# A change to a kernel

A Trainium2 kernel in raw Bass. Each change is traced through the code before it is run; then its result is given, and at the end why.

## The inputs

The reference program's inputs, by name, type and shape:

~~~text
x: float32 [100000, 128]
src: int32 [50000]
dst: int32 [50000]
L0_gnn_W1l: float32 [128, 128]
L0_gnn_b1l: float32 [128]
L0_gnn_W1r: float32 [128, 128]
L0_gnn_W2l: float32 [128, 128]
L0_gnn_b2l: float32 [128]
L0_gnn_W2r: float32 [128, 128]
L1_gnn_W1l: float32 [128, 256]
L1_gnn_b1: float32 [256]
L1_gnn_W1r: float32 [128, 256]
L1_gnn_W2l: float32 [256, 256]
L1_gnn_b2: float32 [256]
L1_gnn_W2r: float32 [256, 256]
L1_gnn_W3l: float32 [256, 128]
L1_gnn_b3: float32 [128]
L1_gnn_W3r: float32 [256, 128]
~~~

## The kernel

This version passes the check below. Parts that the changes do not touch are left out, as marked.

~~~python
from contextlib import ExitStack
import concourse.bass as bass
from concourse import mybir
ALU = mybir.AluOpType
ACT = mybir.ActivationFunctionType
F32 = mybir.dt.float32
F32R = mybir.dt.float32r
I32 = mybir.dt.int32
P = 128
T = 4
GROUP = P * T
EPS = 1e-5
WARM = 34
NOWHERE = 1 << 28
RING = 32
LEAD = 8
BEHIND, AHEAD = 12, 10
class Counter:
    def __init__(self, sem, step=1):
        self.sem, self.step, self.base = sem, step, 0
    def at(self, k):
        return k * self.step + self.base
    def passed(self, k):
        self.base += k * self.step
class Program:
    def __init__(self, nc, ctx, n_nodes, n_edges):
        self.nc, self.ctx, self.N, self.E = nc, ctx, n_nodes, n_edges
        self.groups = -(-n_nodes // GROUP)
        self.etiles = -(-n_edges // P)
        self.slots = self.groups * T
        self.block = max(n for n in range(1, P + 1) if self.slots % n == 0)
        self.names = {}
        self.stage = "all"
    def counter(self, name, step=1):
        if name not in self.names:
            self.names[name] = Counter(self.ctx.enter_context(self.nc.semaphore(name)), step)
        return self.names[name]
    def sb(self, ctx, name, shape, dt=F32):
        return ctx.enter_context(self.nc.sbuf_tensor(f"{name}_{self.stage}", shape, dt))
    def ps(self, ctx, name, shape=(P, 512), dt=F32):
        return ctx.enter_context(self.nc.psum_tensor(f"{name}_{self.stage}", list(shape), dt))
# ... lines 42 to 51 left out
        def _(pool):
            pool.memset(pr.ident[:, :], 0.0).then_inc(s_zero.sem, 1)
            pool.memset(pr.ones[:, :], 1.0).then_inc(s_ones.sem, 1)
            pool.wait_ge(s_zero.sem, 1)
            pool.affine_select(out=pr.ident[:, :], in_=pr.ident[:, :], compare_op=ALU.not_equal, fill=1.0,
                               base=0, pattern=[[-1, P]], channel_multiplier=1).then_inc(s_ident.sem, 1)
            pool.wait_ge(s_ident.sem, 1)
            pool.wait_ge(s_ones.sem, 1)
def edge_tables(pr, src, dst):
    nc, E = pr.nc, pr.E
    J = pr.etiles
    C = -(-E // P)
# ... lines 64 to 72 left out
    rec_dram = nc.dram_tensor("rec_scratch", [P * C], F32, kind="Internal").ap()
    assert 2 * pr.groups >= J + 1, "two edge tiles a group, and one to spare"
    src1, dst1 = src, dst
    RB = -(-2 * pr.groups // P)
    rec_view = rec_dram
    pr.dst_rows = pr.sb(pr.ctx, "dst_rows", [P, RB, P])
    with ExitStack() as c:
# ... lines 80 to 103 left out
        def _(pool):
            pool.iota(pos[:, :], pattern=[[1, C]], base=0, channel_multiplier=C,
                      allow_small_or_imprecise_dtypes=True).then_inc(s_pos.sem, 1)
# ... lines 107 to 110 left out
            def load(to, frm):
                sp.dma_start(to, frm).then_inc(s_load.sem, 16)
                n_loads.append(1)
            def scan_layout(tile, shift):
                lo = 1 if shift < 0 else 0
                if shift < 0:
                    load(tile[0:1, 1:C], dst1[0:C - 1].rearrange("(a n) -> a n", a=1))
                a, b = lo, full
                load(tile[a:b, :], dst1[a * C + shift:b * C + shift].rearrange("(p n) -> p n", n=C))
                left = rest - max(shift, 0)
                load(tile[full:full + 1, 0:left],
                     dst1[full * C + shift:full * C + shift + left].rearrange("(a n) -> a n", a=1))
# ... lines 123 to 138 left out
        N_LOADS = len(n_loads)
        @block.vector
        def _(v):
            def step(ins, k):
                ins.then_inc(s_v.sem, 1)
                v.wait_ge(s_v.sem, k)
# ... lines 145 to 205 left out
K_REC = 19
def window_tables(pr):
    nc, J, G, S = pr.nc, pr.etiles, pr.groups, pr.slots
    WB = pr.block
    B = S // WB
    RB = -(-2 * G // P)
    J2 = 2 * G
    moved = G * GROUP - pr.N
    dst_dram = nc.dram_tensor("dst_scratch", [RB * P, P], F32, kind="Internal").ap()
    slot_dram = nc.dram_tensor("slot_scratch", [S, 2], I32, kind="Internal").ap()
# ... lines 216 to 221 left out
    with ExitStack() as c:
# ... lines 223 to 245 left out
        LAST = 16 + 4 * B
        PER = 4
        @block.gpsimd
        def _(pool):
            pool.iota(pr.iota[:, :], pattern=[[1, P]], base=0, channel_multiplier=0,
                      allow_small_or_imprecise_dtypes=True)
            pool.iota(tile[:, :], pattern=[[WB, B]], base=0, channel_multiplier=1,
                      allow_small_or_imprecise_dtypes=True).then_inc(s_i.sem, 1)
            pool.wait_ge(s_v.sem, LAST)
            pool.wait_ge(s_d.sem, 16)
            for n in range(2 * B):
                pool.indirect_dma_start(got[:, n, :], None, dst_dram,
                                        bass.IndirectOffsetOnAxis(ap=column[:, n:n + 1], axis=0),
                                        bounds_check=RB * P - 1, oob_is_err=False).then_inc(s_g.sem, 16)
        @block.sync
        def _(sp):
            sp.dma_start(dst_dram.rearrange("(b p) q -> p b q", p=P), pr.dst_rows[:, :, :]).then_inc(s_d.sem, 16)
            sp.wait_ge(s_m.sem, 2)
            sp.dma_start(slot_dram.rearrange("(b p) s -> p b s", p=WB), slot[:, :, :]).then_inc(s_s.sem, 16)
            sp.wait_ge(s_s.sem, 16)
            sp.dma_start(pr.t_slot[:, :], slot_dram.rearrange("(a i) s -> a (i s)", a=1)).then_inc(s_s.sem, 16)
            sp.wait_ge(s_s.sem, 32)
# ... lines 268 to 284 left out
            def step(ins):
                steps.append(ins)
                ins.then_inc(s_v.sem, 1)
                v.wait_ge(s_v.sem, len(steps))
# ... lines 289 to 364 left out
        def _(pe):
            for i, cv in enumerate(convs):
                pe.wait_ge(s_in.sem, 64 * (i + 1))
                if i:
                    pe.wait_ge(s_out.sem, 2 * i)
                if cv["turned"]:
                    for m in range(2):
                        pe.transpose(pw[m][:, 0:P], raw[:, m, 0:P], pr.ident[:, :])
                pe.matmul(pbias[:, 0:cv["f_out"]], pr.ones[:, :], brow[0:1, 0:cv["f_out"]], start=True,
                          stop=True).then_inc(s_pe.sem, 1)
# ... lines 375 to 408 left out
def node_base(pr, g):
    return pr.N - GROUP if isinstance(g, int) and g == pr.groups - 1 else g * GROUP
def wait(eng, counter, k):
    if not isinstance(k, int) or k > 0:
        eng.wait_ge(counter.sem, counter.at(k))
def fused_pass(pr, cv):
# ... lines 415 to 418 left out
    h, out, res = cv["h"], cv["out"], cv.get("res")
    norm = res is not None
    ZERO_OP = ALU.max if cv["relu"] else ALU.add
    FUNC = ACT.Relu if cv["relu"] else ACT.Copy
    with ExitStack() as c:
# ... lines 424 to 434 left out
        held = pr.sb(c, "f_held", [1, 1])
        if norm:
            res_in = pr.sb(c, "f_res_in", [P, 2, T, P])
            total = pr.sb(c, "f_total", [P, 2, T, P])
# ... lines 439 to 456 left out
        (s_turned, s_hi, s_lo, s_onehot, s_product, s_copied, s_part, s_sum, s_stats, s_meanvar, s_std, s_rstd,
         s_shift, s_normed, s_index, s_held, s_eturned, s_ehi, s_elo, s_eproduct, s_ringhi, s_ringlo,
         s_eps) = [pr.counter("f_" + x) for x in names]
        s_done, per_group, late = (s_normed, 1, 2) if norm else (s_sum, U, 1)
        block = c.enter_context(nc.Block())
        def steps(eng, step):
            L = LEAD // 2
# ... lines 464 to 472 left out
            for g in range(G - LEAD, G):
                step(g, None, g % 2, g // 2, None)
        def is_last(g):
            return isinstance(g, int) and g == G - 1
        def has(g, back):
            return g is not None and not (isinstance(g, int) and g < back)
        def place(p, a):
            return ((p * 2 + a) % RING) * (2 * fo)
        def view(t, g, width):
            return t[bass.ds(node_base(pr, g), GROUP), 0:width].rearrange("(t p) f -> p t f", p=P)
        @block.sync
        def _(sp):
            def load_rows(g, s):
                wait(sp, s_turned, (g - 1) * kt)
                sp.dma_start(rows_in[:, s, :, :], view(h, g, kt * P)).then_inc(rows_here[s].sem, 16)
            def load_res(g, s):
                wait(sp, s_part, (g - 1) * U)
                sp.dma_start(res_in[:, s, :, :], view(res, g, P)).then_inc(res_here[s].sem, 16)
            def store(g, s):
                wait(sp, s_done, (g + 1) * per_group)
                if is_last(g):
                    wait(sp, stored[1 - s], G // 2)
                sp.dma_start(view(out, g, fo), rows_out[:, s, :, :]).then_inc(stored[s].sem, 16)
            for g in (0, 1):
                load_rows(g, g)
                if norm:
                    load_res(g, g)
            def step(g, s, more):
                if more:
                    load_rows(g + 2, s)
                if has(g, late):
                    store(g - late, (s - late) % 2)
                if more and norm:
                    load_res(g + 2, s)
            for g in (0, 1):
# ... lines 508 to 518 left out
        def _(pool):
            bound = pool.to_reg(pr.N - 1)
            def mark():
                return pool.tensor_tensor(held[:, :], pr.ones[:, 0:1], pr.ones[:, 0:1], ALU.mult)
            def gather(s):
                for a in range(2):
                    pool.indirect_dma_start(e_rows[:, s, a, :], None, h,
                                            bass.IndirectOffsetOnAxis(ap=e_idx[:, s, a:a + 1], axis=0),
                                            bounds_check=bound, oob_is_err=False).then_inc(gathered[s].sem, 16)
            def refill(p, s):
                wait(pool, s_index, p + 1)
                wait(pool, s_held, p - 1)
                mark().then_inc(s_held.sem, 1)
                gather(s)
            def add_residual(g, s, i, u):
                here = slice(u * per, (u + 1) * per)
                if u == 0:
                    wait(pool, res_here[s], i + 1)
                wait(pool, s_copied, g * U + u + 1)
                pool.tensor_tensor(part[:, s, here, :], part[:, s, here, :], res_in[:, s, here, :],
                                   ALU.add).then_inc(s_part.sem, 1)
            def step(g, p, s, i, j):
                if norm and has(g, 1):
                    add_residual(g - 1, 1 - s, i - 1 + s, 1)
                if p is not None and not (isinstance(p, int) and p + 2 >= G):
                    refill(p + 2, s)
                if norm and g is not None:
                    add_residual(g, s, i, 0)
            mark().then_inc(s_held.sem, 1)
# ... lines 548 to 550 left out
            steps(pool, step)
            if norm:
                add_residual(G - 1, 1, G // 2 - 1, 1)
        @block.tensor
        def _(pe):
            def turn_edges(p, s, j):
                wait(pe, gathered[s], j + 1)
                wait(pe, s_elo, p)
                for k in range(kt):
                    for a in range(2):
                        at = (k * 2 + a) * P
                        mm = pe.transpose(e_turned[:, at:at + P], e_rows[:, s, a, k * P:(k + 1) * P], pr.ident[:, :])
                mm.then_inc(s_eturned.sem, 1)
            def turn_nodes(g, s, i):
                wait(pe, rows_here[s], i + 1)
                for k in range(kt):
                    wait(pe, s_lo, g * kt + k - 1)
                    bank = turned[(s * kt + k) % 2]
                    for t in range(T):
                        mm = pe.transpose(bank[:, t * P:(t + 1) * P], rows_in[:, s, t, k * P:(k + 1) * P],
                                          pr.ident[:, :])
                    mm.then_inc(s_turned.sem, 1)
            def warm_up():
                for n in range(WARM):
                    pe.matmul(product[0][:, 0:256], cv["r2"][:, 0, 0, 0:P],
                              cv["r2"][:, 0, :, 0:P], start=True, stop=True)
            def places(g):
                _, at = nc.values_load_multi_w_load_instructions(
                    pr.t_slot[0:1, bass.ds(g * (2 * T), 2 * T)], engines=[mybir.EngineType.PE], min_val=0,
                    max_val=RING - 1, skip_runtime_bounds_check_because="they are numbers modulo RING")
                return at
            def multiply(g, s, at, banks):
                for u in banks:
                    wait(pe, s_onehot, g * U + u + 1)
                    if u == 0:
                        ready = g + LEAD - 1
                        wait(pe, s_lo, (g + 1) * kt)
                        wait(pe, s_ringlo, min(ready, G) if isinstance(g, int) else ready)
                    wait(pe, s_sum, g * U + u - 3)
                    bank = product[s * U + u]
                    if narrow:
                        pe.matmul(bank[:, :], pr.ones_r[:, :], cv["bias2"][:, :, :].rearrange("p a n -> p (a n)"),
                                  start=True, stop=False, skip_group_check=True)
                    for t in range(u * per, (u + 1) * per):
                        to = bank[:, (t % per) * 256:(t % per) * 256 + 256]
                        cols = slice(t * P, (t + 1) * P)
                        for k in range(kt):
                            first = not narrow and k == 0
                            both = cv["r2"][:, k, :, :].rearrange("p a n -> p (a n)")
                            if narrow:
                                pe.matmul(to, t_hi[:, s, k, cols], both, start=False, stop=False,
                                          skip_group_check=True)
                            else:
                                pe.matmul(to, t_hi[:, s, k, cols], cv["r2"][:, k, 0, :], start=first, stop=False)
                                pe.matmul(to, t_hi[:, s, k, cols], cv["r2"][:, k, 1, :], start=False, stop=False)
                            pe.matmul(to[:, 0:fo], t_lo[:, s, k, cols], cv["r2"][:, k, 0, :], start=False,
                                      stop=False, skip_group_check=narrow)
                        for w in range(2):
                            n = 2 * t + w
                            for half in range(1 if narrow else 2):
                                mm = pe.matmul(to, onehot[:, s, n, :],
                                               ring[:, bass.ds(at[n] * (2 * fo) + half * fo, 256)], start=False,
                                               stop=(w == 1 and (narrow or half == 1)), skip_group_check=narrow)
                    mm.then_inc(s_product.sem, 1)
            def project(p, s):
                wait(pe, s_elo, p + 1)
                wait(pe, s_ringlo, p)
                for a in range(2):
                    to = e_product[:, a * fo:(a + 1) * fo]
                    cols = slice(a * P, (a + 1) * P)
                    for k in range(kt):
                        pe.matmul(to, e_hi[:, s, k, cols], cv["l2"][:, k, 0, :], start=(k == 0), stop=False)
                        pe.matmul(to, e_hi[:, s, k, cols], cv["l2"][:, k, 1, :], start=False, stop=False)
                        mm = pe.matmul(to, e_lo[:, s, k, cols], cv["l2"][:, k, 0, :], start=False,
                                       stop=(k == kt - 1))
                mm.then_inc(s_eproduct.sem, 1)
            def step(g, p, s, i, j):
                if g is None and p == LEAD - 1:
                    turn_nodes(0, 0, 0)
                    warm_up()
                if g is not None:
                    at = places(g)
                    if not is_last(g):
                        turn_nodes(g + 1, 1 - s, i + s)
                    multiply(g, s, at, [0])
                if p is not None:
                    project(p, s)
                    if not (isinstance(p, int) and p == G - 1):
                        turn_edges(p + 1, 1 - s, j + s)
                if g is not None:
                    multiply(g, s, at, [1])
            turn_edges(0, 0, 0)
            steps(pe, step)
        @block.scalar
        def _(act):
            def take_numbers(p, s):
                act.activation(e_idx[:, s, :], pr.t_src[:, bass.ds(p * 2, 2)], ACT.Copy).then_inc(s_index.sem, 1)
            def edges_hi(p, s):
                wait(act, s_eturned, p + 1)
                wait(act, s_eproduct, p - 1)
                act.activation(e_hi[:, s, :, :].rearrange("p k n -> p (k n)"), e_turned[:, 0:kt * 2 * P],
                               FUNC).then_inc(s_ehi.sem, 1)
            def nodes_hi(g, s):
                for k in range(kt):
                    wait(act, s_turned, g * kt + k + 1)
                    if k == 0:
                        wait(act, s_product, (g - 1) * U)
                    act.activation(t_hi[:, s, k, :], turned[(s * kt + k) % 2][:, :], FUNC).then_inc(s_hi.sem, 1)
            def copy_half(g, s, u):
                wait(act, s_product, g * U + u + 1)
                wait(act, s_sum, (g - 2) * U + u + 1)
                frm = product[s * U + u][:, :].rearrange("p (t a n) -> p t a n", t=per, a=2)[:, :, 0, :]
                act.activation(part[:, s, u * per:(u + 1) * per, :], frm, ACT.Copy).then_inc(s_copied.sem, 1)
            def ring_hi(p, s):
                wait(act, s_eproduct, p + 1)
                for a in range(2):
                    ins = act.activation(ring[:, bass.ds(place(p, a), fo)], e_product[:, a * fo:(a + 1) * fo],
                                         ACT.Copy, scale=pr.t_rec[:, bass.ds(p * 2 + a, 1)])
                ins.then_inc(s_ringhi.sem, 1)
            def deviation(g, s):
                wait(act, s_meanvar, g + 1)
                act.activation(std[:, s, :], mean_var[:, s, :, 1], ACT.Sqrt, bias=eps[:, :]).then_inc(s_std.sem, 1)
            def normalise(g, s, i):
                wait(act, s_shift, g + 1)
                wait(act, stored[s], i)
                for t in range(T):
                    ins = act.activation(rows_out[:, s, t, :], total[:, s, t, :], ACT.Identity,
                                         scale=rstd[:, s, t:t + 1], bias=shift[:, s, t:t + 1])
                ins.then_inc(s_normed.sem, 1)
            def step(g, p, s, i, j):
                if p is not None:
                    edges_hi(p, s)
                    if not (isinstance(p, int) and p + 2 >= G):
                        take_numbers(p + 2, s)
                if g is None and p == LEAD - 1:
                    nodes_hi(0, 0)
                if narrow and has(g, 1):
                    copy_half(g - 1, 1 - s, 1)
                if g is not None and not is_last(g):
                    nodes_hi(g + 1, 1 - s)
                if norm and has(g, 2):
                    normalise(g - 2, s, i - 1)
                if narrow and g is not None:
                    copy_half(g, s, 0)
                if p is not None:
                    ring_hi(p, s)
                if norm and has(g, 1):
                    deviation(g - 1, 1 - s)
            if norm:
                wait(act, s_eps, 1)
            for p in range(2):
                take_numbers(p, p)
            steps(act, step)
            if narrow:
                copy_half(G - 1, 1, 1)
            if norm:
                normalise(G - 2, 0, G // 2 - 1)
                deviation(G - 1, 1)
                normalise(G - 1, 1, G // 2 - 1)
        @block.vector
        def _(v):
            def edges_lo(p, s):
                wait(v, s_ehi, p + 1)
                v.scalar_tensor_tensor(out=e_lo[:, s, :, :].rearrange("p k n -> p (k n)"),
                                       in0=e_turned[:, 0:kt * 2 * P], scalar=0.0,
                                       in1=e_hi[:, s, :, :].rearrange("p k n -> p (k n)").bitcast(F32),
                                       op0=ZERO_OP, op1=ALU.subtract).then_inc(s_elo.sem, 1)
            def nodes_lo(g, s):
                for k in range(kt):
                    wait(v, s_hi, g * kt + k + 1)
                    v.scalar_tensor_tensor(out=t_lo[:, s, k, :], in0=turned[(s * kt + k) % 2][:, :], scalar=0.0,
                                           in1=t_hi[:, s, k, :].bitcast(F32), op0=ZERO_OP,
                                           op1=ALU.subtract).then_inc(s_lo.sem, 1)
            def compare(g, s, u):
                n0, n = u * T, T
                wait(v, s_product, (g - 2) * U + u + 1)
                v.tensor_tensor(onehot[:, s, n0:n0 + n, :], pr.iota[:, :].unsqueeze(1).to_broadcast([P, n, P]),
                                pr.t_win2[:, bass.ds(g * (2 * T) + n0, n)].unsqueeze(2).to_broadcast([P, n, P]),
                                ALU.is_equal).then_inc(s_onehot.sem, 1)
            def add_up(g, s, i, u):
                n = g * U + u
                here = slice(u * per, (u + 1) * per)
                rows = total if norm else rows_out
                if u == 0 and norm:
                    wait(v, s_normed, g - 1)
                elif u == 0:
                    wait(v, stored[s], i)
                if narrow:
                    wait(v, s_part if norm else s_copied, n + 1)
                    halves = product[s * U + u][:, :].rearrange("p (t a n) -> p t a n", t=per, a=2)
                    v.tensor_tensor(rows[:, s, here, :], halves[:, :, 1, :], part[:, s, here, :],
                                    ALU.add).then_inc(s_sum.sem, 1)
                else:
                    wait(v, s_product, n + 1)
                    frm = product[s * U + u][:, :].rearrange("p (t f) -> p t f", f=fo)
                    v.tensor_tensor(rows[:, s, here, :], frm, cv["bias"][:, :].unsqueeze(1).to_broadcast([P, per, fo]),
                                    ALU.add).then_inc(s_sum.sem, 1)
            def moments(g, s):
                wait(v, s_sum, (g + 1) * U)
                for t in range(T):
                    ins = v.bn_stats(stats[:, s, t, :], total[:, s, t, :])
                ins.then_inc(s_stats.sem, 1)
            def aggregate(g, s):
                wait(v, s_stats, g + 1)
                v.memset(held_v[:, :], 0.0)
                for t in range(T):
                    ins = v.bn_aggr(mean_var[:, s, t, :], stats[:, s, t, :])
                ins.then_inc(s_meanvar.sem, 1)
            def scales(g, s):
                wait(v, s_std, g + 1)
                v.reciprocal(rstd[:, s, :], std[:, s, :]).then_inc(s_rstd.sem, 1)
                wait(v, s_rstd, g + 1)
                v.scalar_tensor_tensor(out=shift[:, s, :], in0=mean_var[:, s, :, 0], scalar=-1.0,
                                       in1=rstd[:, s, :], op0=ALU.mult, op1=ALU.mult).then_inc(s_shift.sem, 1)
            def ring_lo(p, s):
                wait(v, s_ringhi, p + 1)
                for a in range(2):
                    ins = v.scalar_tensor_tensor(out=ring[:, bass.ds(place(p, a) + fo, fo)],
                                                 in0=e_product[:, a * fo:(a + 1) * fo],
                                                 scalar=pr.t_rec[:, bass.ds(p * 2 + a, 1)],
                                                 in1=ring[:, bass.ds(place(p, a), fo)].bitcast(F32),
                                                 op0=ALU.mult, op1=ALU.subtract)
                ins.then_inc(s_ringlo.sem, 1)
            def step(g, p, s, i, j):
                if g is not None and not is_last(g):
                    compare(g + 1, 1 - s, 0)
                if p is not None:
                    edges_lo(p, s)
                if g is None:
                    if p == LEAD - 1:
                        nodes_lo(0, 0)
                        compare(0, 0, 0)
                        compare(0, 0, 1)
                    ring_lo(p, s)
                    return
                if norm and has(g, 2):
                    scales(g - 2, s)
                if not is_last(g):
                    nodes_lo(g + 1, 1 - s)
                    compare(g + 1, 1 - s, 1)
                if has(g, 1):
                    add_up(g - 1, 1 - s, i - 1 + s, 1)
                    if norm:
                        moments(g - 1, 1 - s)
                if norm and has(g, 1):
                    aggregate(g - 1, 1 - s)
                add_up(g, s, i, 0)
                if p is not None:
                    ring_lo(p, s)
            if norm:
                v.memset(eps[:, :], EPS).then_inc(s_eps.sem, 1)
            steps(v, step)
            if norm:
                scales(G - 2, 0)
            add_up(G - 1, 1, G // 2 - 1, 1)
            if norm:
                moments(G - 1, 1)
                aggregate(G - 1, 1)
                scales(G - 1, 1)
    for s in range(2):
        rows_here[s].passed(G // 2)
        stored[s].passed(G // 2)
        gathered[s].passed(G // 2)
        if norm:
            res_here[s].passed(G // 2)
    for q in (s_turned, s_hi, s_lo):
        q.passed(G * kt)
    for q in (s_product, s_sum, s_onehot):
        q.passed(G * U)
    for q in (s_index, s_eturned, s_ehi, s_elo, s_eproduct, s_ringhi, s_ringlo):
        q.passed(G)
    s_held.passed(G - 1)
    if narrow:
        s_copied.passed(G * U)
    if norm:
        s_part.passed(G * U)
        s_eps.passed(1)
        for q in (s_stats, s_meanvar, s_std, s_rstd, s_shift, s_normed):
            q.passed(G)
def dense_pass(pr, cv):
    nc, G = pr.nc, pr.groups
    kt, fo = cv["w"], cv["f_out"]
    U = fo // P
    per = T // U
    h, out, res, relu = cv["h"], cv["out"], cv.get("res"), cv["relu"]
    with ExitStack() as c:
        rows_in = pr.sb(c, "rows_in", [P, 2, T, kt * P])
        res_in = pr.sb(c, "res_in", [P, 2, T, fo]) if res is not None else None
        t_hi = pr.sb(c, "t_hi", [P, 2, kt, GROUP], F32R)
        t_lo = pr.sb(c, "t_lo", [P, 2, kt, GROUP], F32R)
        rows_out = pr.sb(c, "rows_out", [P, 2, T, fo])
        turned = [pr.ps(c, f"turned{i}") for i in range(2)]
        product = [pr.ps(c, f"product{i}") for i in range(4)]
        s_in = [pr.counter(f"rows_in{i}", 16) for i in range(2)]
        s_res = [pr.counter(f"res_in{i}", 16) for i in range(2)]
        s_t, s_hi, s_lo = pr.counter("turned_ready"), pr.counter("hi_ready"), pr.counter("lo_ready")
        s_mm, s_sum, s_out = pr.counter("product_ready"), pr.counter("biased"), pr.counter("rows_ready")
        s_st = [pr.counter(f"stored{i}", 16) for i in range(2)]
        block = c.enter_context(nc.Block())
        def each(eng, body):
            body(0, 0, True)
            body(1, 1, True)
            with eng.Fori(1, G // 2 - 1) as i:
                body(i * 2, 0, False)
                body(i * 2 + 1, 1, False)
            body(G - 2, 0, False)
            body(G - 1, 1, False)
        def view(t, g, width):
            n0 = node_base(pr, g)
            return t[bass.ds(n0, GROUP), 0:width].rearrange("(t p) f -> p t f", p=P)
        def half(g):
            return g // 2 if isinstance(g, int) else g // 2
        @block.sync
        def _(sp):
            def load(g, s, first):
                if not first:
                    sp.wait_ge(s_t.sem, s_t.at((g - 1) * kt))
                sp.dma_start(rows_in[:, s, :, :], view(h, g, kt * P)).then_inc(s_in[s].sem, 16)
                if res is not None:
                    if not first:
                        sp.wait_ge(s_out.sem, s_out.at((g - 1) * U))
                    sp.dma_start(res_in[:, s, :, :], view(res, g, fo)).then_inc(s_res[s].sem, 16)
            def store(g, s):
                sp.wait_ge(s_out.sem, s_out.at((g + 1) * U))
                if isinstance(g, int) and g == G - 1:
                    sp.wait_ge(s_st[1 - s].sem, s_st[1 - s].at(G // 2))
                sp.dma_start(view(out, g, fo), rows_out[:, s, :, :]).then_inc(s_st[s].sem, 16)
            load(0, 0, True)
            load(1, 1, True)
            with sp.Fori(0, G // 2 - 2) as i:
                for s in range(2):
                    store(i * 2 + s, s)
                    load(i * 2 + s + 2, s, False)
            for g in range(G - 4, G - 2):
                store(g, g % 2)
                load(g + 2, g % 2, False)
            store(G - 2, 0)
            store(G - 1, 1)
            for s in range(2):
                sp.wait_ge(s_st[s].sem, s_st[s].at(G // 2))
        def count2(g):
            return g // 2
        @block.tensor
        def _(pe):
            def transposes(g, i, s):
                pe.wait_ge(s_in[s].sem, s_in[s].at(i + 1))
                for k in range(kt):
                    n = g * kt + k
                    bank = (s * kt + k) % 2
                    if not (isinstance(g, int) and n < 2):
                        pe.wait_ge(s_lo.sem, s_lo.at(n - 1))
                    for t in range(T):
                        mm = pe.transpose(turned[bank][:, t * P:(t + 1) * P],
                                          rows_in[:, s, t, k * P:(k + 1) * P], pr.ident[:, :])
                    mm.then_inc(s_t.sem, 1)
            def products(g, i, s):
                pe.wait_ge(s_lo.sem, s_lo.at((g + 1) * kt))
                for u in range(U):
                    n = g * U + u
                    bank = product[(s * U + u) % 4]
                    if not (isinstance(g, int) and g * U + u < 2 * U):
                        pe.wait_ge(s_out.sem, s_out.at(n - 2 * U + 1))
                    for tt in range(per):
                        t = u * per + tt
                        to = bank[:, tt * fo:(tt + 1) * fo]
                        cols = slice(t * P, (t + 1) * P)
                        for k in range(kt):
                            pe.matmul(to, t_hi[:, s, k, cols], cv["r_hi"][:, k, :], start=(k == 0), stop=False)
                            pe.matmul(to, t_hi[:, s, k, cols], cv["r_lo"][:, k, :], start=False, stop=False)
                            mm = pe.matmul(to, t_lo[:, s, k, cols], cv["r_hi"][:, k, :], start=False,
                                           stop=(k == kt - 1))
                    mm.then_inc(s_mm.sem, 1)
            transposes(0, 0, 0)
            def both(g, i, s, more):
                if more:
                    transposes(g + 1, i + s, 1 - s)
                products(g, i, s)
            both(0, 0, 0, True)
            both(1, 0, 1, True)
            with pe.Fori(1, G // 2 - 1) as i:
                both(i * 2, i, 0, True)
                both(i * 2 + 1, i, 1, True)
            both(G - 2, G // 2 - 1, 0, True)
            both(G - 1, G // 2 - 1, 1, False)
        @block.scalar
        def _(act):
            def body(g, s, first):
                for k in range(kt):
                    n = g * kt + k
                    act.wait_ge(s_t.sem, s_t.at(n + 1))
                    if not first and k == 0:
                        act.wait_ge(s_mm.sem, s_mm.at((g - 1) * U))
                    act.activation(t_hi[:, s, k, :], turned[(s * kt + k) % 2][:, :],
                                   ACT.Relu if relu else ACT.Copy).then_inc(s_hi.sem, 1)
            each(act, body)
        @block.vector
        def _(v):
            def halves(g, s):
                for k in range(kt):
                    n = g * kt + k
                    v.wait_ge(s_hi.sem, s_hi.at(n + 1))
                    v.scalar_tensor_tensor(out=t_lo[:, s, k, :], in0=turned[(s * kt + k) % 2][:, :],
                                           scalar=0.0, in1=t_hi[:, s, k, :].bitcast(F32),
                                           op0=ALU.max if relu else ALU.add,
                                           op1=ALU.subtract).then_inc(s_lo.sem, 1)
            def sums(g, i, s, first):
                for u in range(U):
                    n = g * U + u
                    v.wait_ge(s_mm.sem, s_mm.at(n + 1))
                    if u == 0 and not first:
                        v.wait_ge(s_st[s].sem, s_st[s].at(i))
                    to = rows_out[:, s, u * per:(u + 1) * per, :]
                    frm = product[(s * U + u) % 4][:, :].rearrange("p (t f) -> p t f", f=fo)
                    bias = cv["bias"][:, :].unsqueeze(1).to_broadcast([P, per, fo])
                    if res is None:
                        v.tensor_tensor(to, frm, bias, ALU.add).then_inc(s_out.sem, 1)
                    else:
                        v.tensor_tensor(to, frm, bias, ALU.add).then_inc(s_sum.sem, 1)
                        v.wait_ge(s_sum.sem, s_sum.at(n + 1))
                        v.wait_ge(s_res[s].sem, s_res[s].at(i + 1))
                        v.tensor_tensor(to, to, res_in[:, s, u * per:(u + 1) * per, :],
                                        ALU.add).then_inc(s_out.sem, 1)
            halves(0, 0)
            halves(1, 1)
            sums(0, 0, 0, True)
            halves(2, 0)
            sums(1, 0, 1, True)
            with v.Fori(1, G // 2 - 1) as i:
                halves(i * 2 + 1, 1)
                sums(i * 2, i, 0, False)
                halves(i * 2 + 2, 0)
                sums(i * 2 + 1, i, 1, False)
            halves(G - 1, 1)
            sums(G - 2, G // 2 - 1, 0, False)
            sums(G - 1, G // 2 - 1, 1, False)
    for s in range(2):
        s_in[s].passed(G // 2)
        s_st[s].passed(G // 2)
        if res is not None:
            s_res[s].passed(G // 2)
    for q in (s_t, s_hi, s_lo):
        q.passed(G * kt)
    for q in (s_mm, s_out) + ((s_sum,) if res is not None else ()):
        q.passed(G * U)
def edge_pass(pr, cv):
# ... lines 996 to 1017 left out
            def carrier(n):
                pool.wait_ge(s_held.sem, s_held.at(n))
                pool.tensor_tensor(held[:, :], pr.ones[:, 0:1], pr.ones[:, 0:1], ALU.mult).then_inc(s_held.sem, 1)
            bound = pool.to_reg(pr.N - 1)
            pool.tensor_tensor(held[:, :], pr.ones[:, 0:1], pr.ones[:, 0:1], ALU.mult).then_inc(s_held.sem, 1)
            def gather():
                pool.indirect_dma_start(rows[:, :], None, h, bass.IndirectOffsetOnAxis(ap=i_src[:, :], axis=0),
                                        bounds_check=bound, oob_is_err=False).then_inc(s_got.sem, 16)
            def add():
                pool.indirect_dma_start(out, bass.IndirectOffsetOnAxis(ap=i_out[:, :], axis=0), proj[:, :], None,
                                        bounds_check=bound, oob_is_err=False,
                                        compute_op=ALU.add).then_inc(s_add.sem, 16)
# ... lines 1030 to 1101 left out
        def view(t, g):
            return t[bass.ds(node_base(pr, g), GROUP), :].rearrange("(t p) f -> p t f", p=P)
        def each(eng, body):
            body(0, 0, 0)
            body(1, 0, 1)
            with eng.Fori(1, G // 2 - 1) as i:
                body(i * 2, i, 0)
                body(i * 2 + 1, i, 1)
            body(G - 2, G // 2 - 1, 0)
            body(G - 1, G // 2 - 1, 1)
        @block.sync
        def _(sp):
            def load(g, i, s):
                if not (isinstance(i, int) and i == 0):
                    sp.wait_ge(s_y.sem, s_y.at(g - 1))
                sp.dma_start(rows[:, s, :, :], view(frm, g)).then_inc(s_in[s].sem, 16)
            each(sp, load)
        @block.scalar
        def _(act):
            act.wait_ge(s_eps.sem, s_eps.at(1))
            def body(g, i, s):
                act.wait_ge(s_mv.sem, s_mv.at(g + 1))
                act.activation(std[:, s, :, 0], mv[:, s, :, 1], ACT.Sqrt, bias=eps[:, :]).then_inc(s_sd.sem, 1)
                act.wait_ge(s_y.sem, s_y.at(g + 1))
                if isinstance(g, int) and g == G - 1:
                    act.wait_ge(s_st[1 - s].sem, s_st[1 - s].at(G // 2))
                act.dma_start(view(to, g), done[:, s, :, :]).then_inc(s_st[s].sem, 16)
            each(act, body)
            for s in range(2):
                act.wait_ge(s_st[s].sem, s_st[s].at(G // 2))
# ... lines 1132 to 1160 left out
def build(nc, x, src, dst, a_wl1, a_b1, a_wr1, a_wl2, a_b2, a_wr2, b_wl1, b_b1, b_wr1, b_wl2, b_b2, b_wr2,
          b_wl3, b_b3, b_wr3, out):
    N = x.shape[0]
    def scratch(name, width):
        return nc.dram_tensor(name, [N, width], F32, kind="Internal").ap()
# ... lines 1166 to 1197 left out
_INS = ["x", "src", "dst", "L0_gnn_W1l", "L0_gnn_b1l", "L0_gnn_W1r", "L0_gnn_W2l", "L0_gnn_b2l", "L0_gnn_W2r",
        "L1_gnn_W1l", "L1_gnn_b1", "L1_gnn_W1r", "L1_gnn_W2l", "L1_gnn_b2", "L1_gnn_W2r", "L1_gnn_W3l",
        "L1_gnn_b3", "L1_gnn_W3r"]
def kernel(**inputs):
# ... lines 1202 to 1207 left out
    for name in _INS:
        a = _np.ascontiguousarray(inputs[name])
        arrays[f"in_{name}_dram"] = a
        args.append(nc.dram_tensor(f"in_{name}_dram", a.shape, _mybir.dt.from_np(a.dtype), kind="ExternalInput").ap())
    shape = inputs["x"].shape
    args.append(nc.dram_tensor("out_0_dram", shape, F32, kind="ExternalOutput").ap())
# ... lines 1214 to 1217 left out
~~~

## The check

Each version is built for the chip and then run in the instruction-level simulator with its race detector on. The run must end, and the outputs must be finite and agree with the reference within bounds. A version can fail by a data race, a semaphore race, a deadlock, NaN or inf, wrong values, a read of memory that it has not written, or a refusal by the build. The simulator fills memory that was never written with NaN and refuses most reads of bytes that still belong to an earlier tile. The race detector takes semaphore waits and drains, with what follows from them, as order. Queue order serves between TensorE's matmuls and transposes, except in the row-tile case below; on another engine it does not order a compute instruction's write after an earlier compute instruction's read, whatever the distance. It also counts as data races, when nothing orders them, two engines on one PSUM bank and 32-partition quadrant, reads included; two matmuls from different row tiles of one tiling mode into one bank and quadrant; and two Pool instructions in which different Q7 cores both read or both write the same 16 partitions, the cores being counted from each operand's start partition. A wait on an engine's compute instruction covers its earlier compute instructions. Most reads of SBUF or PSUM bytes last written under another tensor's name are refused, padding included.

## Change 1, to the kernel above

~~~diff
--- before.py
+++ after.py
@@ -772,7 +772,7 @@
                                                  op0=ALU.mult, op1=ALU.subtract)
                 ins.then_inc(s_ringlo.sem, 1)
             def step(g, p, s, i, j):
-                if g is not None and not is_last(g):
+                if norm and g is not None and not is_last(g):
                     compare(g + 1, 1 - s, 0)
                 if p is not None:
                     edges_lo(p, s)
@@ -787,9 +787,13 @@
                     scales(g - 2, s)
                 if not is_last(g):
                     nodes_lo(g + 1, 1 - s)
-                    compare(g + 1, 1 - s, 1)
+                    if norm:
+                        compare(g + 1, 1 - s, 1)
                 if has(g, 1):
                     add_up(g - 1, 1 - s, i - 1 + s, 1)
+                if not norm and not is_last(g):
+                    compare(g + 1, 1 - s, 0)
+                    compare(g + 1, 1 - s, 1)
                     if norm:
                         moments(g - 1, 1 - s)
                 if norm and has(g, 1):
~~~

### Trace

1. The diff, hunk by hunk.
 - Hunk 1, Vector `step`: `compare(g + 1, 1 - s, 0)` at the head of the step gains the condition `norm`. It touches `onehot`, `s_product` (waited) and `s_onehot` (incremented).
 - Hunk 2, first part: `compare(g + 1, 1 - s, 1)` after `nodes_lo` gains `if norm:`.
 - Hunk 2, second part: after `add_up(g - 1, ..., 1)` a new `if not norm and not is_last(g):` holds both compares. The unchanged lines `if norm: moments(g - 1, 1 - s)` keep their indentation and follow directly. They touch `stats`, `s_sum` and `s_stats`.

2. Compare calls with `norm` false. Step g now runs `edges_lo`, `nodes_lo(g+1)`, `add_up(g-1, u=1)`, `compare(g+1, 0)`, `compare(g+1, 1)`, `add_up(g, 0)`, `ring_lo`. Does the order of increments on `s_onehot` stay? At g None, `compare(0,0,0)` and `compare(0,0,1)` give 1 and 2; step 0 gives 3 and 4, and step G-2 ends at 2G. This equals `q.passed(G * U)` with U = 2.

3. Can the later compare block TensorE in that mode? `multiply(g+1, [0])` waits for `s_onehot` at 2(g+1)+1, which step g supplies. Before it, Vector waits in `add_up(g-1, 1)` for the product 2g, finished in TensorE's step g-1. For g = 5 that is product 10, from `multiply(4, [1])`. `multiply(5, [0])` needs `s_sum` at 7 and `multiply(5, [1])` needs 8. `add_up(3, 1)` in Vector step 4 supplies the 8th. The compares of group 6 wait for products 9 and 10, already made. No cycle forms here.

4. Is `onehot` overwritten early? Slot 1-s was last read by group g-1; `compare(g+1, u)` still does `wait(v, s_product, (g - 2) * U + u + 1)` with its own argument g+1, which gives 2(g-1)+u+1, the last matmul of that half. The write of each half therefore stays ordered after its reader.

5. Compare calls with `norm` true. Hunk 1 leaves u=0 at the head, and hunk 2 leaves u=1 after `nodes_lo`. Both are where they were, with the same counts.

6. Which block owns `moments` now? The parse is:
 `if has(g, 1): add_up(...)`
 `if not norm and not is_last(g): compare; compare; if norm: moments(g - 1, 1 - s)`.
 The inner `if norm` lies under `not norm`, so it is never true. Every `moments` inside `step` has vanished. The only call left is `moments(G - 1, 1)` after `steps(v, step)`.

7. Who else increments `s_stats`? Only `ins.then_inc(s_stats.sem, 1)` in `moments`. Who waits? `aggregate`: `wait(v, s_stats, g + 1)`. With `norm` true, Vector at g=0 skips `aggregate`, since `has(0, 1)` is false. At g=1 it runs `add_up(0, 0, 0, 1)`, skips `moments(0)`, and reaches `if norm and has(g, 1): aggregate(0, 0)`. That waits for `s_stats` >= base + 1 while the value is base + 0.

8. Could the trailing `moments(G - 1, 1)` release it? It sits later on the same Vector queue, behind the blocked wait. Vector executes its stream in order, so it is never reached. The other engines stop as well: `add_up(1, ..., 0)` never runs, so `s_sum` stays at 2; Activation's `deviation(0)` waits for `s_meanvar` 1; `normalise(0)` waits for `s_shift`; and sync's `store(0)` waits for `s_normed` 1. TensorE soon stops too: `multiply(3, [0])` needs `s_sum` at 3.

9. Is the norm form used at all? `norm = res is not None`, and `build` is partly left out, so the call with `res` is not printed. The fused pass carries `res_in`, `total`, `s_part`, `scales` and `deviation` solely for that form. It is narrow only, since `res_in` is P wide and Pool's `add_residual` works on `part`. Its use is therefore very likely, though not proven by printed lines.

10. Could another failure come earlier? No operand changes, no memory grows, and a fused pass without `res` runs by steps 2 to 4. Stale `stats` are never read, because `aggregate` never passes its wait.

11. Weighing: the compare move is safe, while the lost `moments` starves `s_stats` on every schedule of a fused pass with residual. The forecast is a hang at `aggregate(0)`, with Vector waiting on a semaphore that only its own later instruction would raise.

Verdict before the run: it deadlocks (chance of passing: 3 in 100).

### Result

The version deadlocked.

~~~text
DeadlockException: Deadlock detected!
simulate(): machine quiescent with 15 timeline(s) still parked — deadlock:
  Core 0: DVE waits for an instruction of its own.
  The program has branches, so an instruction said to be still to come may never run.
  Core 0: DVE is stuck at I-5526 (Memset, kernel.py:755): f_stats (Sem138) is 0 and must be >= 1. DVE I-5965 (BNStats, kernel.py:751) would add 1, bu
~~~

## Trying a fix

Steps 6 and 7 found this fault. The message shows Vector parked at the `memset` of `aggregate`, line 755, with `f_stats` at 0 against 1; the `BNStats` of line 751 belongs to `moments`. The repair must return the call in `step` to `has(g, 1)`, after `add_up` and before `aggregate`.

~~~diff
--- before.py
+++ after.py
@@ -792,9 +792,9 @@
                 if has(g, 1):
                     add_up(g - 1, 1 - s, i - 1 + s, 1)
+                    if norm:
+                        moments(g - 1, 1 - s)
                 if not norm and not is_last(g):
                     compare(g + 1, 1 - s, 0)
                     compare(g + 1, 1 - s, 1)
-                    if norm:
-                        moments(g - 1, 1 - s)
                 if norm and has(g, 1):
                     aggregate(g - 1, 1 - s)
~~~

With `norm` true the Vector stream is again that of the passing kernel, so `s_stats` rises once a group before `aggregate` waits. With `norm` false only the two compares stay moved; their waits and the total of `s_onehot` are unchanged. The remaining risk is an ordering that the early compare supplied by chance in the form without residual, either a cycle with TensorE or a race on `onehot`. Steps 3 and 4 speak against both. Chance of passing: 91 in 100.

The patched version passed the check.

The run confirms that the residual form completes with `moments` back under `has(g, 1)`, and that the delayed compares pass beside it; it says nothing of a chip, on which the patched version was not run. The patch cures the fault. It adds no wait and gives up no part of the change. The call could also stand inside `if norm and has(g, 1):`, just before `aggregate(g - 1, 1 - s)`.

## Why change 1 failed

The deciding rule comes from the code and the message: an in-order engine cannot pass a wait that only its own later instruction satisfies. The Trainium skill's pages on PSUM and on debugging hangs agree: the VectorE queue is strict FIFO, and an unsatisfiable wait hangs a kernel. Before the change, every group's `moments` stood ahead of its `aggregate` on the Vector queue: in the same step, or, for the last group, in the lines after `steps(v, step)`. A chip would hang too (not run).

The trace in hindsight. The forecast of a deadlock was right; steps 6 and 7 decided it. One detail in step 8 names a real need but not the wait that blocks first: "TensorE soon stops too: `multiply(3, [0])` needs `s_sum` at 3". That function waits first for `s_onehot` at 3 * 2 + 0 + 1 = 7, while Vector, stopped in step 1, has made 6, so the `s_onehot` wait blocks first. The stop may come earlier still, at `project`, but the schedule in `steps` is left out. The verdict does not depend on it.

Step 9 rested on the left-out `build`; the reported wait settles that a residual pass is used. The counts in steps 2 to 4 hold, and the patched version keeps those moved compares.

To carry over. When a block is inserted ahead of nested lines in a step function, re-parse which condition now owns each following call, and check that in each mode every semaphore wait still has the calls that raise its count, and that such a call on the waiting engine itself stands ahead of the wait.
